# A change to a kernel

A Trainium2 kernel in Tile for eight cores. Each change is traced through the code before it is run; then its result is given, and at the end why.

## The reference

~~~python
import numpy as np
import jax
import jax.numpy as jnp
def _softmax(x, axis=-1):
    return jax.nn.softmax(x, axis=axis)
def _gelu(x):
    return jax.nn.gelu(x, approximate=True)
def _silu(x):
    return jax.nn.silu(x)
def _sigmoid(x):
    return jax.nn.sigmoid(x)
def _layernorm(x, axis=-1, eps=1e-05):
    m = jnp.mean(x, axis=axis, keepdims=True)
    v = jnp.var(x, axis=axis, keepdims=True)
    return (x - m) / jnp.sqrt(v + eps)
def _scatter_add(tgt, idx, src, axis=0):
    return tgt.at[idx].add(src)
def _segment_sum(src, seg, n):
    return jax.ops.segment_sum(src, seg, n)
kernel_name = 'mk_prb_d1_jaxref_r8_58ccf2'
def setup_float32(seed: int=0):
    np.random.seed(seed)
    _w = jnp.asarray
    def _L0_attn_setup():
        import jax, jax.numpy as jnp
        import numpy as np
        B, S, D = (2, 256, 256)
        N_HEADS, N_KV_HEADS = (16, 4)
        HEAD_DIM = D // N_HEADS
        def _apply_rope(xh, positions):
            Dh = xh.shape[-1]
            half = Dh // 2
            freqs = 1.0 / 10000.0 ** (jnp.arange(half, dtype=jnp.float32) / half)
            angles = positions[:, None].astype(jnp.float32) * freqs[None, :]
            cos, sin = (jnp.cos(angles), jnp.sin(angles))
            xp = xh.reshape(*xh.shape[:-1], half, 2)
            x0, x1 = (xp[..., 0], xp[..., 1])
            r0 = x0 * cos - x1 * sin
            r1 = x0 * sin + x1 * cos
            return jnp.stack([r0, r1], axis=-1).reshape(xh.shape)
        key = jax.random.key(0)
        ks = jax.random.split(key, 5)
        x = jax.random.normal(ks[0], (B, S, D), dtype=jnp.float32)
        W_q = jax.random.normal(ks[1], (D, D), dtype=jnp.float32) * 0.02
        W_k = jax.random.normal(ks[2], (D, N_KV_HEADS * HEAD_DIM), dtype=jnp.float32) * 0.02
        W_v = jax.random.normal(ks[3], (D, N_KV_HEADS * HEAD_DIM), dtype=jnp.float32) * 0.02
        W_o = jax.random.normal(ks[4], (D, D), dtype=jnp.float32) * 0.02
        return {'x': x, 'W_q': W_q, 'W_k': W_k, 'W_v': W_v, 'W_o': W_o}
    _L0_attn_in = _L0_attn_setup()
    def _L0_ffn_setup():
        import jax, jax.numpy as jnp
        import numpy as np
        NUM_EXPERTS = 8
        TOP_K = 2
        HIDDEN = 256
        INTER = 256
        SWIGLU_LIMIT = 7.0
        BATCH, SEQ = (4, 256)
        key = jax.random.key(0)
        k0, k1, k2, k3, k4 = jax.random.split(key, 5)
        x = jax.random.normal(k0, (BATCH, SEQ, HIDDEN), jnp.float32)
        Wr = jax.random.normal(k1, (HIDDEN, NUM_EXPERTS), jnp.float32) * 0.02
        Wg = jax.random.normal(k2, (NUM_EXPERTS, HIDDEN, INTER), jnp.float32) * 0.02
        Wu = jax.random.normal(k3, (NUM_EXPERTS, HIDDEN, INTER), jnp.float32) * 0.02
        Wd = jax.random.normal(k4, (NUM_EXPERTS, INTER, HIDDEN), jnp.float32) * 0.02
        return {'hidden_states': x, 'Wr': Wr, 'Wg': Wg, 'Wu': Wu, 'Wd': Wd}
    _L0_ffn_in = _L0_ffn_setup()
    _d = {'L0_attn_x': _L0_attn_in['x'], 'L0_attn_W_q': _L0_attn_in['W_q'], 'L0_attn_W_k': _L0_attn_in['W_k'], 'L0_attn_W_v': _L0_attn_in['W_v'], 'L0_attn_W_o': _L0_attn_in['W_o'], 'L0_ffn_Wr': _L0_ffn_in['Wr'], 'L0_ffn_Wg': _L0_ffn_in['Wg'], 'L0_ffn_Wu': _L0_ffn_in['Wu'], 'L0_ffn_Wd': _L0_ffn_in['Wd']}
    _x0 = _d['L0_attn_x']
    _d['L0_attn_x'] = jax.random.normal(jax.random.fold_in(jax.random.key(0), 1), (2, 1024, 256), dtype=_x0.dtype)
    del _x0
    return _d
def reference_float32(L0_attn_x, L0_attn_W_q, L0_attn_W_k, L0_attn_W_v, L0_attn_W_o, L0_ffn_Wr, L0_ffn_Wg, L0_ffn_Wu, L0_ffn_Wd):
    def _L0_attn_ref(x, W_q, W_k, W_v, W_o):
        import jax, jax.numpy as jnp
        import numpy as np
        B, S, D = (2, 256, 256)
        N_HEADS, N_KV_HEADS = (16, 4)
        HEAD_DIM = D // N_HEADS
        def _apply_rope(xh, positions):
            Dh = xh.shape[-1]
            half = Dh // 2
            freqs = 1.0 / 10000.0 ** (jnp.arange(half, dtype=jnp.float32) / half)
            angles = positions[:, None].astype(jnp.float32) * freqs[None, :]
            cos, sin = (jnp.cos(angles), jnp.sin(angles))
            xp = xh.reshape(*xh.shape[:-1], half, 2)
            x0, x1 = (xp[..., 0], xp[..., 1])
            r0 = x0 * cos - x1 * sin
            r1 = x0 * sin + x1 * cos
            return jnp.stack([r0, r1], axis=-1).reshape(xh.shape)
        b, s, d = x.shape
        positions = jnp.arange(s)
        rep = N_HEADS // N_KV_HEADS
        Q = (x @ W_q).reshape(b, s, N_HEADS, HEAD_DIM).transpose(0, 2, 1, 3)
        K = (x @ W_k).reshape(b, s, N_KV_HEADS, HEAD_DIM).transpose(0, 2, 1, 3)
        V = (x @ W_v).reshape(b, s, N_KV_HEADS, HEAD_DIM).transpose(0, 2, 1, 3)
        Qr = _apply_rope(Q, positions)
        K_rep = jnp.tile(K, (1, rep, 1, 1))
        V_rep = jnp.tile(V, (1, rep, 1, 1))
        Kr = _apply_rope(K_rep, positions)
        scores = jnp.einsum('bhqd,bhkd->bhqk', Qr, Kr) / HEAD_DIM ** 0.5
        weights = jax.nn.softmax(scores, axis=-1)
        out = jnp.einsum('bhqk,bhkd->bhqd', weights, V_rep)
        out = out.transpose(0, 2, 1, 3).reshape(b, s, d)
        return out @ W_o
    def _L0_ffn_ref(hidden_states, Wr, Wg, Wu, Wd):
        import jax, jax.numpy as jnp
        import numpy as np
        NUM_EXPERTS = 8
        TOP_K = 2
        HIDDEN = 256
        INTER = 256
        SWIGLU_LIMIT = 7.0
        BATCH, SEQ = (4, 256)
        router_logits = jnp.einsum('bsh,he->bse', hidden_states, Wr)
        topk_logits, selected = jax.lax.top_k(router_logits, TOP_K)
        router_probs = jax.nn.softmax(topk_logits, axis=-1)
        out = jnp.zeros_like(hidden_states)
        for e in range(NUM_EXPERTS):
            w_e = jnp.where(selected == e, router_probs, 0.0).sum(axis=-1, keepdims=True)
            g = jnp.einsum('bsh,hi->bsi', hidden_states, Wg[e])
            g = jnp.clip(jax.nn.silu(g), -SWIGLU_LIMIT, SWIGLU_LIMIT)
            u = jnp.einsum('bsh,hi->bsi', hidden_states, Wu[e])
            h = jnp.einsum('bsi,ih->bsh', g * u, Wd[e])
            out = out + h * w_e
        return out
    x = L0_attn_x
    xn = _layernorm(x, axis=-1)
    x = x + _L0_attn_ref(xn, L0_attn_W_q, L0_attn_W_k, L0_attn_W_v, L0_attn_W_o) + _L0_ffn_ref(xn, L0_ffn_Wr, L0_ffn_Wg, L0_ffn_Wu, L0_ffn_Wd)
    return x
_drawn_inputs = setup_float32
def setup_float32(seed=0):
    import zlib
    import numpy as np
    out = dict(_drawn_inputs(seed))
    spreads = {}
    factors = {'L0_attn_W_q': 8.0,
     'L0_attn_W_k': 8.0,
     'L0_attn_W_v': 8.0,
     'L0_attn_W_o': 8.0,
     'L0_ffn_Wr': 5.458,
     'L0_ffn_Wg': 4.736,
     'L0_ffn_Wu': 4.683,
     'L0_ffn_Wd': 4.686}
    for name, (base, spread) in spreads.items():
        noise = np.random.default_rng([zlib.crc32(name.encode()), seed]).standard_normal(out[name].shape)
        drawn = base * np.exp(spread * noise) if base else spread * noise
        out[name] = jnp.asarray(drawn.astype(out[name].dtype))
    for name, factor in factors.items():
        out[name] = (out[name] * factor).astype(out[name].dtype)
    return out
def setup_inputs():
    return {k: jnp.asarray(v).astype(jnp.bfloat16) for k, v in setup_float32(0).items()}
def reference(**inputs):
    out = reference_float32(**{k: v.astype(jnp.float32) for k, v in inputs.items()})
    return jax.tree.map(lambda v: v.astype(jnp.bfloat16), out)
~~~

## The kernel

This version passes the check below.

~~~python
import math
import ml_dtypes
import numpy as np
import concourse.bass as bass
from concourse import mybir
BF = mybir.dt.bfloat16
F32 = mybir.dt.float32
ACT = mybir.ActivationFunctionType
ALU = mybir.AluOpType
AX = mybir.AxisListType
S = 1024
D = 256
NH = 16
NKV = 4
HD = 16
NE = 8
LIMIT = 7.0
EPS = 1e-5
DEN_LO = 1e-25
DEN_HI = 1e30
def input_shard_spec():
    return {"L0_attn_x": ("core_a", None, None)}
def rope_tables():
    pos = np.arange(S, dtype=np.float64)
    half = HD // 2
    freq = 1.0 / 10000.0 ** (np.arange(half) / half)
    ang = pos[None, :] * freq[:, None]
    c = np.repeat(np.cos(ang), 2, axis=0)
    s = np.repeat(np.sin(ang), 2, axis=0)
    csk = np.tile(np.concatenate([c, s], 0), (4, 1))
    cos = np.tile(c, (8, 1))
    sin = np.tile(s, (8, 1))
    csk2 = np.concatenate([csk, csk], 1).astype(ml_dtypes.bfloat16)
    cs = np.stack([cos, sin], 1).astype(ml_dtypes.bfloat16)
    return csk2, cs
def kernel(tc, ins, outs):
    nc = tc.nc
    x_d = ins["L0_attn_x"]
    out_d = outs[0]
    csk_np, cs_np = rope_tables()
    csk_d = nc.inline_tensor(csk_np, name="rope_k")
    cs_d = nc.inline_tensor(cs_np, name="rope_q")
    id_d = nc.inline_tensor(np.eye(128).astype(ml_dtypes.bfloat16), name="ident128")
    from contextlib import ExitStack
    with ExitStack() as st:
        const = st.enter_context(tc.sbuf_pool(name="const", bufs=1))
        work = st.enter_context(tc.sbuf_pool(name="work", bufs=4))
        epool = st.enter_context(tc.sbuf_pool(name="epool", bufs=14))
        ps = st.enter_context(tc.psum_pool(name="ps", bufs=1))
        count = [0]
        def bank(b, shape, dt=F32):
            count[0] += 1
            return ps.tile(shape, dt, offset=2048 * b, name="ps%d" % count[0])
        x_sb = const.tile([128, 8, D], BF, name="x_sb")
        cs = const.tile([128, 2, 256], BF, name="cs")
        csk = const.tile([128, S], BF, name="csk")
        pid = nc.sync.partition_id()
        off = nc.sync.snap((pid % 4) * 256)
        def load_x(b, o):
            nc.sync.dma_start(out=x_sb[:, 2 * b:2 * b + 2, :], in_=x_d[0, bass.ds(o, 256), :].rearrange("(t p) d -> p t d", p=128))
        load_x(0, off)
        offs = [off] + [nc.sync.snap(((pid + b) % 4) * 256) for b in range(1, 4)]
        for b in range(1, 4):
            load_x(b, offs[b])
        nc.sync.dma_start(out=cs[:], in_=cs_d[:, :, bass.ds(off, 256)])
        nc.sync.dma_start(out=csk[:], in_=csk_d[:, bass.ds(off, S)])
        wq = const.tile([128, 2, D], BF, name="wq")
        wk = const.tile([128, 2, 64], BF, name="wk")
        wv = const.tile([128, 2, 64], BF, name="wv")
        wr = const.tile([128, 2, NE], BF, name="wr")
        wo = const.tile([128, 2, D], BF, name="wo")
        ident = const.tile([128, 128], BF, name="ident")
        kp = "(k p) n -> p k n"
        eps_t = const.tile([128, 1], F32, name="eps_t")
        junk = const.tile([128, 1], F32, name="junk")
        nc.vector.memset(eps_t[:], EPS)
        nc.scalar.activation(junk[:], eps_t[:], ACT.Exp)
        nc.scalar.dma_start(out=wq[:], in_=ins["L0_attn_W_q"].rearrange(kp, p=128))
        nc.scalar.dma_start(out=ident[:], in_=id_d[:, :])
        nc.scalar.dma_start(out=wk[:], in_=ins["L0_attn_W_k"].rearrange(kp, p=128))
        nc.scalar.dma_start(out=wv[:], in_=ins["L0_attn_W_v"].rearrange(kp, p=128))
        nc.sync.dma_start(out=wr[:], in_=ins["L0_ffn_Wr"].rearrange(kp, p=128))
        wg = const.tile([128, NE, 2, D], BF, name="wg")
        wu = const.tile([128, NE, 2, D], BF, name="wu")
        wd = const.tile([128, NE, 2, D], BF, name="wd")
        ek = "e (k p) n -> p e k n"
        for e0 in range(0, NE, 2):
            for w, nm in ((wg, "L0_ffn_Wg"), (wu, "L0_ffn_Wu"), (wd, "L0_ffn_Wd")):
                nc.sync.dma_start(out=w[:, e0:e0 + 2], in_=ins[nm][e0:e0 + 2].rearrange(ek, p=128))
        nc.sync.dma_start(out=wo[:], in_=ins["L0_attn_W_o"].rearrange(kp, p=128))
        mhalf = const.tile([128, 1], F32, name="mhalf")
        ones = const.tile([128, 512], BF, name="ones")
        vaug = const.tile([128, 8, NKV, HD + 1], BF, name="vaug")
        wqa = const.tile([128, 2, NH, 2, HD], BF, name="wqa")
        wqb = const.tile([128, 2, NH, 2, HD], BF, name="wqb")
        wkx = const.tile([128, 2, NKV, 2, HD], BF, name="wkx")
        stats = const.tile([128, 8, 6], F32, name="stats")
        mv = const.tile([128, 8, 2], F32, name="mv")
        rstd = const.tile([128, 8], F32, name="rstd")
        kscale = const.tile([128, 2], F32, name="kscale")
        nmr = const.tile([128, 2], F32, name="nmr")
        xn = const.tile([128, 2, D], BF, name="xn")
        xnT = const.tile([128, 2, 256], BF, name="xnT")
        xT = const.tile([128, 2, S], BF, name="xT")
        csr = const.tile([128, 2, 256], BF, name="csr")
        wqc = const.tile([128, 2, D], BF, name="wqc")
        xs = const.tile([128, 6, D], BF, name="xs")
        wvc = const.tile([128, 2, 64], BF, name="wvc")
        kk = const.tile([128, S], BF, name="kk")
        qq = const.tile([128, 4, 256], BF, name="qq")
        lg = const.tile([128, 2, NE], F32, name="lg")
        wgt = const.tile([128, 2, NE], BF, name="wgt")
        wbc = const.tile([128, NE, 256], BF, name="wbc")
        act_t = const.tile([128, 2, NE, 2, 128], BF, name="act_t")
        fin = [const.tile([128, D + 2 * h], BF, name="fin%d" % h) for h in range(2)]
        every = [const.tile([128, 8, D + 2 * h], BF, name="every%d" % h) for h in range(2)]
        okays = const.tile([128, 2, NH], F32, name="okays")
        attn = const.tile([128, 2, NH, HD], BF, name="attn")
        avg = const.tile([128, 128], BF, name="avg")
        ones_f = const.tile([128, 128], F32, name="ones_f")
        def prep_consts():
            nc.gpsimd.memset(ones[:], 1.0)
            nc.gpsimd.memset(mhalf[:], -0.5)
            nc.gpsimd.memset(avg[:], 1.0 / D)
            nc.gpsimd.memset(ones_f[:], 1.0)
            nc.gpsimd.memset(vaug[:, :, :, HD:HD + 1], 1.0)
        def center_weights(b):
            cm = bank(b, [128, 384])
            def means(w, c0, n):
                for k in range(2):
                    nc.tensor.matmul(cm[:, c0:c0 + n], avg[:], w[:, k, :], start=(k == 0), stop=(k == 1))
            def center_q():
                means(wq, 0, D)
                nc.vector.tensor_tensor(wqc[:], wq[:], cm[:, 0:D].unsqueeze(1).to_broadcast([128, 2, D]), ALU.subtract)
            def center_k():
                means(wk, D, 64)
                out = wkx[:].rearrange("p k h u (i two) -> p k h u i two", two=2)
                w_p = wk[:].rearrange("p k (h i two) -> p k h i two", two=2, i=8)
                m_p = cm[:, D:D + 64].rearrange("p (h i two) -> p h i two", two=2, i=8)
                for k in range(2):
                    nc.vector.tensor_tensor(wkx[:, k, :, 0, :], wk[:, k].rearrange("p (h d) -> p h d", d=HD), cm[:, D:D + 64].rearrange("p (h d) -> p h d", d=HD), ALU.subtract)
                    nc.vector.tensor_tensor(out[:, k, :, 1, :, 0], m_p[:, :, :, 1], w_p[:, k, :, :, 1], ALU.subtract)
                    nc.vector.tensor_tensor(out[:, k, :, 1, :, 1], w_p[:, k, :, :, 0], m_p[:, :, :, 0], ALU.subtract)
            def center_v(b):
                cm = bank(b, [128, 64])
                for k in range(2):
                    nc.tensor.matmul(cm[:], avg[:], wv[:, k, :], start=(k == 0), stop=(k == 1))
                nc.vector.tensor_tensor(wvc[:], wv[:], cm[:].unsqueeze(1).to_broadcast([128, 2, 64]), ALU.subtract)
            return center_q, center_k, center_v
        wqb_v = wqb[:].rearrange("p k h u (i two) -> p (k h) u i two", two=2)
        wq_p = wqc[:].rearrange("p k (h i two) -> p (k h) i two", two=2, i=8)
        def wqa_copy():
            wqa_v = wqa[:].rearrange("p k h u d -> p (k h) u d")
            wq_h = wqc[:].rearrange("p k (h d) -> p (k h) d", d=HD).unsqueeze(2).to_broadcast([128, 2 * NH, 2, HD])
            nc.vector.tensor_copy(out=wqa_v, in_=wq_h)
        def wqb_odd(eng, u):
            f = eng.copy if eng is nc.scalar else eng.tensor_copy
            f(out=wqb_v[:, :, u, :, 1], in_=wq_p[:, :, :, 0])
        def wqb_even(eng, u):
            eng.tensor_scalar(out=wqb_v[:, :, u, :, 0], in0=wq_p[:, :, :, 1], scalar1=-1.0, scalar2=None, op0=ALU.mult)
        def ln_stats(t):
            nc.vector.bn_stats(out=stats[:, t, :], in_=x_sb[:, t, :])
        def ln_aggr(t):
            nc.vector.bn_aggr(out=mv[:, t, :], in_=stats[:, t, :])
        ms = const.tile([128, 8], F32, name="ms")
        mm2 = const.tile([128, 8], F32, name="mm2")
        sq = const.tile([128, D], BF, name="sq")
        def act_stats(t):
            nc.scalar.activation(sq[:], x_sb[:, t, :], ACT.Identity, scale=1.0 / D, accum_out=mv[:, t, 0:1])
            nc.scalar.activation(sq[:], x_sb[:, t, :], ACT.Square, scale=1.0 / 16, accum_out=ms[:, t:t + 1])
        def act_var(t0, t1):
            nc.gpsimd.tensor_tensor(mm2[:, t0:t1], mv[:, t0:t1, 0], mv[:, t0:t1, 0], ALU.mult)
            nc.gpsimd.tensor_tensor(mv[:, t0:t1, 1], ms[:, t0:t1], mm2[:, t0:t1], ALU.subtract)
        def ln_rstd(t0, t1):
            nc.gpsimd.tensor_scalar(out=rstd[:, t0:t1], in0=mv[:, t0:t1, 1], scalar1=0.0, scalar2=EPS, op0=ALU.max, op1=ALU.add)
            nc.gpsimd.tensor_tensor(rstd[:, t0:t1], rstd[:, t0:t1], mhalf[:].to_broadcast([128, t1 - t0]), ALU.pow)
        def key_scale(t):
            nc.gpsimd.tensor_scalar(out=kscale[:, t:t + 1], in0=rstd[:, t:t + 1], scalar1=0.25, scalar2=None, op0=ALU.mult)
        def scale_x(eng, t):
            eng.tensor_scalar(out=xs[:, t - 2, :], in0=x_sb[:, t, :], scalar1=rstd[:, t:t + 1], scalar2=0.0, op0=ALU.mult, op1=ALU.add)
        def own_norm(eng):
            nc.vector.scalar_tensor_tensor(nmr[:], mv[:, 0:2, 0], -1.0, rstd[:, 0:2], ALU.mult, ALU.mult)
            for t in range(2):
                eng.tensor_scalar(out=xn[:, t, :], in0=x_sb[:, t, :], scalar1=rstd[:, t:t + 1], scalar2=nmr[:, t:t + 1], op0=ALU.mult, op1=ALU.add)
        def query_tables(b, t):
            dg = work.tile([128, 128], F32, tag="dg", name="dg")
            nc.vector.tensor_scalar(out=dg[:], in0=ident[:], scalar1=rstd[:, t:t + 1], scalar2=None, op0=ALU.mult)
            bc = bank(b, [128, 128])
            nc.tensor.matmul(bc[:], ones_f[:], dg[:], start=True, stop=True)
            return lambda: nc.vector.tensor_tensor(csr[:, :, t * 128:(t + 1) * 128], cs[:, :, t * 128:(t + 1) * 128], bc[:].unsqueeze(1).to_broadcast([128, 2, 128]), ALU.mult)
        def transposes(b, dst, src, tiles, eng):
            n = len(tiles)
            pt = bank(b, [128, 2, n, 128], BF)
            for j, t in enumerate(tiles):
                for k in range(2):
                    nc.tensor.transpose(pt[:, k, j, :], src[:, t, k * 128:(k + 1) * 128], ident[:])
            view = pt[:].rearrange("p k t c -> p k (t c)")
            if eng is nc.scalar:
                eng.copy(out=dst, in_=view)
            else:
                eng.tensor_copy(out=dst, in_=view)
        def kproj(b, c0, n):
            pk = bank(b, [128, n])
            for k in range(2):
                nc.tensor.matmul(pk[:], wkx[:, k].rearrange("p h u d -> p (h u d)"), xT[:, k, c0:c0 + n], start=(k == 0), stop=(k == 1))
            return lambda: nc.vector.tensor_tensor(kk[:, c0:c0 + n], pk[:], csk[:, c0:c0 + n], ALU.mult)
        def vproj(b, t0, n):
            pv = bank(b, [128, n, 64])
            for t in range(n):
                for k in range(2):
                    nc.tensor.matmul(pv[:, t, :], xT[:, k, (t0 + t) * 128:(t0 + t + 1) * 128], wvc[:, k, :], start=(k == 0), stop=(k == 1))
            view = pv[:].rearrange("p t (g d) -> p t g d", d=HD)
            if t0 >= 2:
                return lambda: nc.vector.tensor_copy(out=vaug[:, t0:t0 + n, :, 0:HD], in_=view)
            rs = rstd[:, t0:t0 + n].unsqueeze(2).unsqueeze(3).to_broadcast([128, n, NKV, HD])
            return lambda: nc.vector.tensor_tensor(vaug[:, t0:t0 + n, :, 0:HD], view, rs, ALU.mult)
        def qproj(b, h, second):
            pq = bank(b, [128, 4, 128])
            src = wqb if second else wqa
            for rep in range(4):
                for k in range(2):
                    lhsT = src[:, k, rep * 4:rep * 4 + 4].rearrange("p h u d -> p (h u d)")
                    nc.tensor.matmul(pq[:, rep, :], lhsT, xT[:, k, h * 128:(h + 1) * 128], start=(k == 0), stop=(k == 1))
            q = work.tile([128, 4, 128], BF, tag="q%d" % second, bufs=2, name="q%d" % second)
            tab = csr[:, 1 if second else 0, h * 128:(h + 1) * 128].unsqueeze(1).to_broadcast([128, 4, 128])
            return q, lambda: nc.vector.tensor_tensor(q[:], pq[:], tab, ALU.mult)
        def qadd(h, qa, qb):
            nc.vector.tensor_tensor(qq[:, :, h * 128:(h + 1) * 128], qa[:], qb[:], ALU.add)
        def router_logits(b):
            prt = bank(b, [128, 3, NE])
            for t in range(2):
                for k in range(2):
                    nc.tensor.matmul(prt[:, t, :], xT[:, k, t * 128:(t + 1) * 128], wr[:, k, :], start=(k == 0), stop=(k == 1))
            for k in range(2):
                nc.tensor.matmul(prt[:, 2, :], ones[:, 0:128], wr[:, k, :], start=(k == 0), stop=(k == 1))
            rt = const.tile([128, 3, NE], F32, name="rt")
            mx = const.tile([128, 2, 8], F32, name="mx")
            negm = const.tile([128, 2], F32, name="negm")
            nm1 = const.tile([128, 2], F32, name="nm1")
            nc.vector.tensor_copy(out=rt[:], in_=prt[:])
            nc.vector.tensor_scalar(out=negm[:], in0=mv[:, 0:2, 0], scalar1=-1.0, scalar2=None, op0=ALU.mult)
            for t in range(2):
                nc.vector.scalar_tensor_tensor(lg[:, t, :], rt[:, 2, :], negm[:, t:t + 1], rt[:, t, :], ALU.mult, ALU.add)
            nc.vector.tensor_tensor(lg[:], lg[:], rstd[:, 0:2].unsqueeze(2).to_broadcast([128, 2, NE]), ALU.mult)
            for t in range(2):
                nc.vector.max(out=mx[:, t, :], in_=lg[:, t, :])
            nc.vector.tensor_scalar(out=nm1[:], in0=mx[:, :, 0], scalar1=-1.0, scalar2=None, op0=ALU.mult)
            return mx, nm1
        def router_exp(nm1):
            ex = const.tile([128, 2, NE], F32, name="ex")
            for t in range(2):
                nc.scalar.activation(ex[:, t, :], lg[:, t, :], ACT.Exp, bias=nm1[:, t:t + 1], scale=1.0)
            return ex
        def router_weights(mx, ex):
            msk = const.tile([128, 2, NE], F32, name="msk")
            den2 = const.tile([128, 2], F32, name="den2")
            for t in range(2):
                nc.vector.scalar_tensor_tensor(msk[:, t, :], lg[:, t, :], mx[:, t, 1:2], ex[:, t, :], ALU.is_ge, ALU.mult)
            nc.vector.tensor_reduce(out=den2[:], in_=msk[:], axis=AX.X, op=ALU.add)
            nc.vector.reciprocal(den2[:], den2[:])
            nc.vector.tensor_tensor(wgt[:], msk[:], den2[:].unsqueeze(2).to_broadcast([128, 2, NE]), ALU.mult)
        w_dram = st.enter_context(tc.tile_pool(name="dram", bufs=1, space=bass.MemoryType.DRAM)).tile([NE, 256], BF, name="w_dram")
        def w_broadcast(b):
            pw = bank(b, [NE, 256])
            for t in range(2):
                nc.tensor.matmul(pw[:, t * 128:(t + 1) * 128], wgt[:, t, :], ident[:], start=True, stop=True)
            wT = const.tile([NE, 256], BF, name="wT")
            nc.vector.tensor_scalar(out=wT[:], in0=pw[:], scalar1=0.5, scalar2=None, op0=ALU.mult)
            nc.sync.dma_start(out=w_dram[:, :], in_=wT[:])
            nc.sync.dma_start(out=wbc[:], in_=w_dram[:, :].unsqueeze(0).to_broadcast([128, NE, 256]))
        def ffn_mm(p, b=7):
            h, e = divmod(p, NE)
            gu = bank(b, [128, 2, 2, 128])
            for m, w in enumerate((wg, wu)):
                for c in range(2):
                    for k in range(2):
                        nc.tensor.matmul(gu[:, m, c, :], w[:, e, k, c * 128:(c + 1) * 128], xnT[:, k, h * 128:(h + 1) * 128], start=(k == 0), stop=(k == 1))
            return gu
        def ffn_evac(p, gu):
            g = work.tile([128, 2, 2, 128], BF, tag="gu", name="gu_sb")
            nc.vector.tensor_copy(out=g[:], in_=gu[:])
            return g
        def ffn_tanh(g):
            t = work.tile([128, 2, 128], F32, tag="t", name="t")
            nc.scalar.activation(t[:], g[:, 0], ACT.Tanh, scale=0.5)
            return t
        def ffn_uw(p, g, eng):
            h, e = divmod(p, NE)
            uw = work.tile([128, 2, 128], BF, tag="uw", name="uw")
            wb = wbc[:, e, h * 128:(h + 1) * 128].unsqueeze(1).to_broadcast([128, 2, 128])
            eng.tensor_tensor(uw[:], g[:, 1], wb, ALU.mult)
            return uw
        def ffn_gate(g, t):
            a = work.tile([128, 2, 128], BF, tag="a", name="a")
            nc.vector.scalar_tensor_tensor(a[:], t[:], 1.0, g[:, 0], ALU.add, ALU.mult)
            nc.vector.tensor_scalar(out=a[:], in0=a[:], scalar1=2 * LIMIT, scalar2=-2 * LIMIT, op0=ALU.min, op1=ALU.max)
            return a
        def ffn_act(p, a, uw, eng):
            h, e = divmod(p, NE)
            eng.tensor_tensor(act_t[:, h, e], a[:], uw[:], ALU.mult)
        def down(ps_, o, first=False):
            for p in ps_:
                h, e = divmod(p, NE)
                for c in range(2):
                    nc.tensor.matmul(o[:], act_t[:, h, e, c, :], wd[:, e, c, :], start=(first and p == ps_[0] and c == 0), stop=False)
        def scores(units, bufs, fill=0):
            out = [bank(2 * b, [128, 2, 512]) for b in bufs]
            for _ in range(fill):
                nc.tensor.matmul(out[0][:, 0, :], ones[:, 0:128], ones[:], start=True, stop=True)
            for n, buf in zip(units, out):
                s, j = divmod(n, 2)
                h, kt = divmod(s, 8)
                for g in (2 * j, 2 * j + 1):
                    p0 = 32 * g
                    nc.tensor.matmul(buf[:, g % 2, :], kk[p0:p0 + 32, kt * 128:(kt + 1) * 128], qq[p0:p0 + 32, :, h * 128:(h + 1) * 128], start=True, stop=True)
            return out
        def scores3(s, fill=0):
            return scores((2 * s, 2 * s + 1), (2 * s % 3, (2 * s + 1) % 3), fill)
        def expo(sc, kt):
            e = epool.tile([128, 2, 4, 128], BF, tag="e", name="e")
            nc.scalar.activation(e[:].rearrange("p g r q -> p (g r q)"), sc[:].rearrange("p g q -> p (g q)"), ACT.Exp, scale=kscale[:, kt:kt + 1] if kt < 2 else 0.25)
            return e
        def av_step(step, e, av):
            kt, pair = divmod(step % 16, 2)
            for gi in range(2):
                g = 2 * pair + gi
                for rep in range(4):
                    hd = rep * 4 + g
                    nc.tensor.matmul(av[:, hd * (HD + 1):(hd + 1) * (HD + 1)], e[:, gi, rep, :], vaug[:, kt, g, :], start=(step % 16 == 0 and gi == 0 and rep == 0), stop=True, skip_group_check=True)
        NA = NH * (HD + 1)
        def attn_norm(h, av):
            view = av[:, 0:NA].rearrange("p (n d) -> p n d", d=HD + 1)
            rec = work.tile([128, NH], F32, tag="rec", name="rec")
            nc.vector.reciprocal(rec[:], view[:, :, HD])
            nc.vector.tensor_tensor(attn[:, h], view[:, :, 0:HD], rec[:].unsqueeze(2).to_broadcast([128, NH, HD]), ALU.mult)
        def attn_T(h, b):
            pt = bank(b, [128, 2, 128], BF)
            flat = attn[:, h].rearrange("p n d -> p (n d)")
            for k in range(2):
                nc.tensor.transpose(pt[:, k, :], flat[:, k * 128:(k + 1) * 128], ident[:])
            aT = work.tile([128, 2, 128], BF, tag="aT", name="aT")
            nc.vector.tensor_copy(out=aT[:], in_=pt[:])
            return aT
        def attn_out(h, aT, o):
            for k in range(2):
                nc.tensor.matmul(o[:], aT[:, k, :], wo[:, k, :], start=False, stop=(k == 1))
            nc.vector.tensor_tensor(fin[h][:, 0:D], o[:], x_sb[:, h, :], ALU.add)
        def exchange(h):
            with tc.collective(replica_groups=[list(range(8))], shared_outs=[every[h][:]], sems=1) as cc:
                (recv,) = cc.sems
                cc.remote_dma_broadcast_einops(every[h][:], fin[h][:], remote_sem=recv, repeat="R p f -> S p R f")
                cc.wait_inc(recv, 16, acquire=[every[h][:]])
            nc.sync.dma_start(out=out_d.rearrange("b (r t p) d -> t p (b r) d", p=128, t=2)[h], in_=every[h][:, :, 0:D])
        def check_rows(h, av):
            den = av[:, 0:NA].rearrange("p (n d) -> p n d", d=HD + 1)[:, :, HD]
            cl = work.tile([128, NH], F32, tag="cl", name="cl")
            nc.vector.tensor_scalar(out=cl[:], in0=den, scalar1=DEN_LO, scalar2=DEN_HI, op0=ALU.max, op1=ALU.min)
            nc.vector.tensor_tensor(okays[:, h], cl[:], den, ALU.is_equal)
        def pack_flag():
            okf = const.tile([128, 1], F32, name="okf")
            nc.vector.tensor_reduce(out=okf[:], in_=okays[:].rearrange("p h n -> p (h n)"), axis=AX.X, op=ALU.add)
            nc.vector.tensor_copy(out=fin[1][:, D:D + 2], in_=okf[:].to_broadcast([128, 2]))
        def read_flag(b):
            oks = const.tile([128, 1], F32, name="oks")
            okb = const.tile([128, 1], BF, name="okb")
            oki = const.tile([1, 1], mybir.dt.int32, name="oki")
            nc.vector.tensor_reduce(out=oks[:], in_=every[1][:, :, D], axis=AX.X, op=ALU.add)
            nc.vector.tensor_scalar(out=okb[:], in0=oks[:], scalar1=8.0 * 2 * NH, scalar2=None, op0=ALU.is_equal)
            pf = bank(b, [1, 1])
            nc.tensor.matmul(pf[:], okb[:], ones[:, 0:1], start=True, stop=True)
            nc.vector.tensor_copy(out=oki[:], in_=pf[:])
            return nc.values_load(oki[0:1, 0:1], min_val=0, max_val=128)
        def shifted_attention():
            for t in range(2):
                dg = work.tile([128, 128], F32, tag="dg", name="dg")
                nc.vector.tensor_scalar(out=dg[:], in0=ident[:], scalar1=rstd[:, t:t + 1], scalar2=None, op0=ALU.mult)
                bc = bank(0, [128, 128])
                nc.tensor.matmul(bc[:], ones_f[:], dg[:], start=True, stop=True)
                nc.vector.tensor_tensor(kk[:, t * 128:(t + 1) * 128], kk[:, t * 128:(t + 1) * 128], bc[:], ALU.mult)
            for h in range(2):
                for hd in range(NH):
                    rep, g = divmod(hd, 4)
                    p0 = 32 * g
                    sc = bank(2 * (hd % 2), [128, 2, 512])
                    for j in range(2):
                        nc.tensor.matmul(sc[:, j], qq[p0:p0 + 32, rep, h * 128:(h + 1) * 128], kk[p0:p0 + 32, j * 512:(j + 1) * 512], start=True, stop=True)
                    nmax = work.tile([128, 1], F32, tag="nmax", name="nmax")
                    den = work.tile([128, 1], F32, tag="den", name="den")
                    nc.vector.tensor_reduce(out=nmax[:], in_=sc[:].rearrange("p j n -> p (j n)"), axis=AX.X, op=ALU.max)
                    nc.vector.tensor_scalar(out=nmax[:], in0=nmax[:], scalar1=-0.25, scalar2=None, op0=ALU.mult)
                    pr = epool.tile([128, 2, 4, 128], BF, tag="e", name="e")
                    nc.scalar.activation(pr[:].rearrange("p g r q -> p (g r q)"), sc[:].rearrange("p j n -> p (j n)"), ACT.Exp, bias=nmax[:], scale=0.25, accum_out=den[:])
                    pt = bank(4 + hd % 2, [128, 8, 128], BF)
                    for kt in range(8):
                        nc.tensor.transpose(pt[:, kt, :], pr[:, kt // 4, kt % 4, :], ident[:])
                    prT = epool.tile([128, 2, 4, 128], BF, tag="e", name="e")
                    prT_v = prT[:].rearrange("p g r q -> p (g r) q")
                    nc.vector.tensor_copy(out=prT_v, in_=pt[:])
                    pa = bank(6, [128, HD])
                    for kt in range(8):
                        nc.tensor.matmul(pa[:], prT[:, kt // 4, kt % 4, :], vaug[:, kt, g, 0:HD], start=(kt == 0), stop=(kt == 7))
                    nc.vector.reciprocal(den[:], den[:])
                    nc.vector.tensor_scalar(out=attn[:, h, hd, :], in0=pa[:], scalar1=den[:], scalar2=None, op0=ALU.mult)
                aT = attn_T(h, 7)
                o = bank(7, [128, D])
                down(list(range(8 * h, 8 * h + 8)), o, True)
                attn_out(h, aT, o)
                exchange(h)
        E = mybir.EngineType
        with tc.manual_schedule(engines={E.PE, E.Activation, E.DVE, E.Pool}):
            prep_consts()
            warm = bank(0, [128, 512])
            def spin(n):
                for _ in range(n):
                    nc.tensor.matmul(warm[:], ones[:, 0:128], ones[:], start=True, stop=True)
            spin(5)
            center_q, center_k, center_v = center_weights(1)
            center_q()
            transposes(4, xT[:, :, 0:256], x_sb, [0, 1], nc.scalar)
            ln_stats(0)
            ln_aggr(0)
            ln_rstd(0, 1)
            key_scale(0)
            wqa_copy()
            center_k()
            spin(4)
            k0 = kproj(5, 0, 256)
            wqb_odd(nc.scalar, 0)
            wqb_odd(nc.scalar, 1)
            qt = query_tables(3, 0)
            qa, qam = qproj(6, 0, 0)
            wqb_even(nc.vector, 0)
            wqb_even(nc.vector, 1)
            qt()
            qb, qbm = qproj(7, 0, 1)
            for t in range(1, 5):
                act_stats(t)
            qam()
            qbm()
            k0()
            qadd(0, qa, qb)
            act_var(1, 3)
            ln_rstd(1, 3)
            key_scale(1)
            scale_x(nc.gpsimd, 2)
            act_var(3, 5)
            ln_rstd(3, 5)
            es = {}
            sc = scores3(0, 6)
            center_v(4)
            for t in range(5, 8):
                ln_stats(t)
            for t in range(5, 8):
                ln_aggr(t)
            for t in (3, 4):
                scale_x(nc.gpsimd, t)
            ln_rstd(5, 8)
            es[0] = expo(sc[0], 0)
            nsc = scores3(1, 2)
            es[1] = expo(sc[1], 0)
            sc = nsc
            transposes(7, xT[:, :, 256:512], xs, [0, 1], nc.vector)
            km = kproj(6, 256, 256)
            km()
            for t in range(5, 8):
                scale_x(nc.vector, t)
            own_norm(nc.gpsimd)
            es[2] = expo(sc[0], 1)
            mx, nm1 = router_logits(7)
            nsc = scores3(2, 2)
            es[3] = expo(sc[1], 1)
            sc = nsc
            vm = vproj(6, 0, 2)
            vm()
            transposes(7, xT[:, :, 512:1024], xs, [2, 3, 4, 5], nc.vector)
            es[4] = expo(sc[0], 2)
            nsc = scores3(3, 2)
            km2 = kproj(6, 512, 512)
            km2()
            es[5] = expo(sc[1], 2)
            sc = nsc
            ex = router_exp(nm1)
            transposes(7, xnT[:], xn, [0, 1], nc.vector)
            router_weights(mx, ex)
            vm = vproj(6, 2, 6)
            vm()
            half0 = (10, 11, 12, 13, 14, 15, 16, 18)
            half1 = (19, 20, 22, 23, 24, 26, 27, 28)
            ffn_at = {n: p for p, n in enumerate(half0 + half1)}
            ffn_bank = [7, 7, 5, 4, 7, 5, 4, 7] + [5, 7] * 4
            gates, tanhs = [], []
            todo = list(range(6))
            av = o = None
            def av_steps(n, lim):
                for s_ in [s for s in todo[:n] if s < lim]:
                    av_step(s_, es[s_], av)
                    todo.remove(s_)
            def run_gates(eng):
                for p, g, uw, t in gates:
                    ffn_act(p, ffn_gate(g, t), uw, eng)
                gates.clear()
            def run_tanhs(n):
                for item in [i for i in tanhs if i[3] <= n]:
                    p, g, uw, _ = item
                    gates.append((p, g, uw, ffn_tanh(g)))
                    tanhs.remove(item)
            def piece(n):
                p = ffn_at[n]
                g = ffn_evac(p, ffn_mm(p, ffn_bank[p]))
                return p, g, ffn_uw(p, g, nc.vector if n in (22, 23) else nc.gpsimd)
            for n in range(6, 32):
                w, odd = divmod(n, 2)
                es[n] = expo(sc[odd], w % 8)
                if n in (6, 8, 10):
                    nsc = scores3(w + 1, 2 if n < 10 else 1)
                elif 13 <= n < 31:
                    sc[1 - odd] = scores((n + 1,), ((n + 1) % 2,))[0]
                run_gates(nc.vector if n in (21, 22, 31) else nc.gpsimd)
                if n == 6:
                    w_broadcast(7)
                elif n == 8:
                    query_tables(6, 1)()
                    qa, qam = qproj(7, 1, 0)
                    qb, qbm = qproj(6, 1, 1)
                    qam()
                    qbm()
                    qadd(1, qa, qb)
                    av = bank(6, [128, 512])
                if n in (7, 9, 11):
                    sc = nsc
                if n >= 10:
                    if n == 18:
                        av = bank(6, [128, 512])
                    if n == 10:
                        item = piece(n)
                    av_steps(3 if n < 16 else 2, 16 if n < 18 else 32)
                    if n == 16:
                        attn_norm(0, av)
                        check_rows(0, av)
                if n in ffn_at and n > 10:
                    item = piece(n)
                if n == 18:
                    aT = attn_T(0, 4)
                elif n == 20:
                    o = bank(4, [128, D])
                    down([0, 1, 2, 3], o, True)
                elif n == 21:
                    down([4, 5, 6], o)
                elif n == 22:
                    down([7], o)
                    attn_out(0, aT, o)
                    exchange(0)
                elif n == 26:
                    o = bank(4, [128, D])
                    down([8, 9], o, True)
                elif n > 26:
                    down([n - 17], o)
                run_tanhs(n)
                if n in ffn_at:
                    tanhs.append(item + (n + 2,))
                todo.append(n)
            av_steps(len(todo) - 1, 32)
            run_gates(nc.vector)
            av_steps(1, 32)
            run_tanhs(99)
            attn_norm(1, av)
            check_rows(1, av)
            pack_flag()
            run_gates(nc.vector)
            aT = attn_T(1, 0)
            down([15], o)
            attn_out(1, aT, o)
            exchange(1)
            good = read_flag(2)
        with tc.If(good != 128, preferred_fallthrough_block=False):
            shifted_attention()
~~~

## The check

Each version is built for the chip and then run in the instruction-level simulator with its race detector on. The run must end, and the outputs must be finite and agree with the reference within bounds. A version can fail by a data race, a semaphore race, a deadlock, NaN or inf, wrong values, a read of memory that it has not written, or a refusal by the build. The simulator fills memory that was never written with NaN and refuses most reads of bytes that still belong to an earlier tile. Tile gives a tile its slot at its first write; tiles of one tag take their slots in the order in which the code first writes them, while other ready work may be reordered; a deadlock over slots is found when the kernel is built. The race detector takes semaphore waits and drains, with what follows from them, as order. Queue order serves between TensorE's matmuls and transposes, except in the row-tile case below; on another engine it does not order a compute instruction's write after an earlier compute instruction's read, whatever the distance. It also counts as data races, when nothing orders them, two engines on one PSUM bank and 32-partition quadrant, reads included; two matmuls from different row tiles of one tiling mode into one bank and quadrant; and two Pool instructions in which different Q7 cores both read or both write the same 16 partitions, the cores being counted from each operand's start partition. A wait on an engine's compute instruction covers its earlier compute instructions. Most reads of SBUF or PSUM bytes last written under another tensor's name are refused, padding included.

## Change 1, to the kernel above

~~~diff
--- before.py
+++ after.py
@@ -318,7 +318,7 @@
             return scores((2 * s, 2 * s + 1), (2 * s % 3, (2 * s + 1) % 3), fill)
         def expo(sc, kt):
             e = epool.tile([128, 2, 4, 128], BF, tag="e", name="e")
-            nc.scalar.activation(e[:].rearrange("p g r q -> p (g r q)"), sc[:].rearrange("p g q -> p (g q)"), ACT.Exp, scale=kscale[:, kt:kt + 1] if kt < 2 else 0.25)
+            nc.scalar.activation(e[:].rearrange("p g r q -> p (g r q)"), sc[:].rearrange("p g q -> p (g q)"), ACT.Exp, scale=8.0)
             return e
         def av_step(step, e, av):
             kt, pair = divmod(step % 16, 2)
~~~

### Trace

1. One hunk, inside `expo`. The scale of `ACT.Exp` goes from `kscale[:, kt:kt + 1] if kt < 2 else 0.25` to the constant `8.0`. It touches the value of each `e` tile (tag `e`, `bufs=14`), read from the two-bank `sc` tiles. No bank, shape, semaphore or tag changes.

2. Is the operand legal, and do orders move? An ACTIVATE takes scale as an immediate or as a pointer operand, as the Trainium skill's page on ScalarE states, and the old code already used the immediate 0.25 for `kt >= 2`. For `kt < 2` the read of `kscale` goes away. `key_scale(0)` and `key_scale(1)` still write `kscale`, now without a reader. The accesses left to `expo` are the PSUM read and the `e` write, both tracked as before. No race arises here.

3. How large are the exponents? `L0_attn_W_q` and `L0_attn_W_k` have standard deviation 0.02 * 8 = 0.16. With 256 normalised inputs, each Q and K element has about 0.16 * 16 = 2.56. A dot product over 16 dimensions then has 2.56 * 2.56 * 4, about 26. At 0.25 the logit spread is about 6.6; at 8.0 it is about 210. Float32 exp overflows near 88, so roughly a third of the entries become inf. Own tiles (`kt` 0 and 1) also lose `rstd`, which is near 1 and changes little.

4. First trip: `es[0] = expo(sc[0], 0)` covers two groups, four heads each and 128 queries by 128 keys. That is over 130,000 entries, so inf appears in the first tile. Middle trip n=16 and last n=31 behave alike.

5. What follows in `av_step`? `e` multiplies `vaug`. The ones column gives den = inf. The V columns mix +inf and -inf, so NaN enters `av`. In `attn_norm`, `reciprocal` of inf is 0, and 0 times inf or NaN is NaN. `attn`, then `fin[0]` and `every[0]` carry NaN to `out_d`.

6. Does the runtime guard catch it? `check_rows` clamps den into [1e-25, 1e30]: inf becomes 1e30, and `is_equal` against inf gives 0. `pack_flag` then sums fewer than 32. `read_flag` compares the eight-core sum with 8.0 * 2 * 16 = 256, so `okb` is 0, `pf` is 0 and `good` is 0. The value lies in 0..128, and `good != 128` is taken on every core, since each receives all eight flags.

7. Is the branch right? In `shifted_attention`, `kk` columns 0 to 255 are multiplied by the `rstd` broadcast, which the main path had left to `kscale`. Other columns come from `xs`, already scaled. Scores use `scale=0.25` with `bias=nmax[:]`, independent of `expo`. Head hd = 4*rep + g matches `av_step`. `vaug`, `act_t`, `x_sb` and `wo` are unpolluted. `attn` is rewritten head by head from `pa`, and `fin[h][:, 0:D]`, `every[h]` and `out_d` are rewritten through `attn_out` and `exchange`. The final output would thus be finite and correct, if the run reaches it.

8. Could the branch race or stall? Score tiles alternate banks 0-1 and 2-3; hd=0 and hd=2 use different row tiles in one bank pair, but the DVE and ACT reads of hd=0 lie between the two uses. Bank 7 passes from `pt` to `o` after the copy into `aT`. The tag `e` needs two tiles per head out of 14 slots. Each exchange has its own collective. Nothing printed closes a cycle.

9. Is inf on the way tolerated? The outputs end finite, yet inf in `e` and NaN in `av`, `attn` and `fin` arise on every schedule before the branch. The check lists NaN or inf as a failure, and its simulator uses NaN as the mark of bad data. Whether an intermediate that a later branch overwrites counts is not settled by the printed lines.

10. Weighing: wrong values are unlikely, since the guard trips; races and build refusals are closed by steps 2 and 8. The certain event is overflow in the first `expo` tile. The forecast is a stop on non-finite values, with a substantial chance that the fallback carries the run to a correct end.

Verdict before the run: it produces NaN or inf (chance of passing: 42 in 100).

### Result

The version produced NaN or inf.

~~~text
concourse.bass_interp.WorkerFailure: Worker process crashed during simulation: 1 (exit code 1), 2 (exit code 1), 3 (exit code 1), 4 (exit code 1), 5 (exit code 1), 6 (exit code 1), 7 (exit code 1), 8 (exit code 1)
Worker 1 raised bass_rust.NonfiniteError: dt.float32@ps8_281_set:[[1024, 128], [1, 1024]]_acted has 42982 nonfinite elements, 32.79266357421875%
(The other workers' errors are in this exception's `raised`, and on stderr.)
~~~

## Trying a fix

Steps 3, 4 and 10 found this fault. Worker 1's message names the activated values of a 128 by 1024 score tile: 42982 of 131072, or 32.79 percent, nonfinite, as `scale=8.0` predicts. Repair: pre-divide keys by 32 and put `rstd` in own keys; mend the fallback's scale too.

~~~diff
--- before.py
+++ after.py
@@ -31,5 +31,5 @@
     cos = np.tile(c, (8, 1))
     sin = np.tile(s, (8, 1))
-    csk2 = np.concatenate([csk, csk], 1).astype(ml_dtypes.bfloat16)
+    csk2 = (np.concatenate([csk, csk], 1) / 32.0).astype(ml_dtypes.bfloat16)
     cs = np.stack([cos, sin], 1).astype(ml_dtypes.bfloat16)
     return csk2, cs
@@ -98,5 +98,4 @@
         mv = const.tile([128, 8, 2], F32, name="mv")
         rstd = const.tile([128, 8], F32, name="rstd")
-        kscale = const.tile([128, 2], F32, name="kscale")
         nmr = const.tile([128, 2], F32, name="nmr")
         xn = const.tile([128, 2, D], BF, name="xn")
@@ -175,6 +174,10 @@
             nc.gpsimd.tensor_scalar(out=rstd[:, t0:t1], in0=mv[:, t0:t1, 1], scalar1=0.0, scalar2=EPS, op0=ALU.max, op1=ALU.add)
             nc.gpsimd.tensor_tensor(rstd[:, t0:t1], rstd[:, t0:t1], mhalf[:].to_broadcast([128, t1 - t0]), ALU.pow)
-        def key_scale(t):
-            nc.gpsimd.tensor_scalar(out=kscale[:, t:t + 1], in0=rstd[:, t:t + 1], scalar1=0.25, scalar2=None, op0=ALU.mult)
+        def scale_keys(b, t):
+            dg = work.tile([128, 128], F32, tag="dg", name="dg")
+            nc.vector.tensor_scalar(out=dg[:], in0=ident[:], scalar1=rstd[:, t:t + 1], scalar2=None, op0=ALU.mult)
+            bc = bank(b, [128, 128])
+            nc.tensor.matmul(bc[:], ones_f[:], dg[:], start=True, stop=True)
+            nc.vector.tensor_tensor(kk[:, t * 128:(t + 1) * 128], kk[:, t * 128:(t + 1) * 128], bc[:], ALU.mult)
         def scale_x(eng, t):
             eng.tensor_scalar(out=xs[:, t - 2, :], in0=x_sb[:, t, :], scalar1=rstd[:, t:t + 1], scalar2=0.0, op0=ALU.mult, op1=ALU.add)
@@ -372,10 +375,4 @@
             return nc.values_load(oki[0:1, 0:1], min_val=0, max_val=128)
         def shifted_attention():
-            for t in range(2):
-                dg = work.tile([128, 128], F32, tag="dg", name="dg")
-                nc.vector.tensor_scalar(out=dg[:], in0=ident[:], scalar1=rstd[:, t:t + 1], scalar2=None, op0=ALU.mult)
-                bc = bank(0, [128, 128])
-                nc.tensor.matmul(bc[:], ones_f[:], dg[:], start=True, stop=True)
-                nc.vector.tensor_tensor(kk[:, t * 128:(t + 1) * 128], kk[:, t * 128:(t + 1) * 128], bc[:], ALU.mult)
             for h in range(2):
                 for hd in range(NH):
@@ -388,7 +385,7 @@
                     den = work.tile([128, 1], F32, tag="den", name="den")
                     nc.vector.tensor_reduce(out=nmax[:], in_=sc[:].rearrange("p j n -> p (j n)"), axis=AX.X, op=ALU.max)
-                    nc.vector.tensor_scalar(out=nmax[:], in0=nmax[:], scalar1=-0.25, scalar2=None, op0=ALU.mult)
+                    nc.vector.tensor_scalar(out=nmax[:], in0=nmax[:], scalar1=-8.0, scalar2=None, op0=ALU.mult)
                     pr = epool.tile([128, 2, 4, 128], BF, tag="e", name="e")
-                    nc.scalar.activation(pr[:].rearrange("p g r q -> p (g r q)"), sc[:].rearrange("p j n -> p (j n)"), ACT.Exp, bias=nmax[:], scale=0.25, accum_out=den[:])
+                    nc.scalar.activation(pr[:].rearrange("p g r q -> p (g r q)"), sc[:].rearrange("p j n -> p (j n)"), ACT.Exp, bias=nmax[:], scale=8.0, accum_out=den[:])
                     pt = bank(4 + hd % 2, [128, 8, 128], BF)
                     for kt in range(8):
@@ -421,5 +418,4 @@
             ln_aggr(0)
             ln_rstd(0, 1)
-            key_scale(0)
             wqa_copy()
             center_k()
@@ -439,8 +435,8 @@
             qbm()
             k0()
+            scale_keys(3, 0)
             qadd(0, qa, qb)
             act_var(1, 3)
             ln_rstd(1, 3)
-            key_scale(1)
             scale_x(nc.gpsimd, 2)
             act_var(3, 5)
@@ -453,4 +449,5 @@
             for t in range(5, 8):
                 ln_aggr(t)
+            scale_keys(6, 1)
             for t in (3, 4):
                 scale_x(nc.gpsimd, t)
~~~

Eight times one thirty-second is 0.25, and division by 32 is exact in bf16, so every logit regains its range. Own keys get `rstd` before their scores. Banks 3 and 6 have been read by then, and tag `dg` needs four tiles of four. The main risks are one extra bf16 rounding of 256 keys and the new PE and DVE order, where no cycle is visible. A pass is likely. Chance of passing: 88 in 100.

The patched version passed the check.

The pass confirms that the folded factor keeps the exponentials finite and the outputs within bounds (the patched version was not run on a chip). The patch cures the fault and keeps the constant `8.0`. For the first 128 queries, the scores of the second own key tile now wait for that tile's `rstd`, which they did not need before; those of the first tile already waited for its `rstd`, through `csr` and `qq`. The pass does not prove the edits in `shifted_attention`, and no hunk was tested alone. The parameter `kt` of `expo` is left unused.

## Why change 1 failed

The rule that decides, a stop on a nonfinite intermediate even where a later branch would rewrite it, comes from the message. `expo` subtracts no maximum, so only the size of its argument protects it. Before the change the factor 0.25, with `rstd` for own keys, gave that protection.

On a chip only the checker objects, by the printed code: the infinite denominators fail `check_rows`, `good != 128` holds, and `shifted_attention` rewrites the outputs (not run).

The trace in hindsight. The forecast was right, and by the real cause. Steps 3 and 4 decided it. Step 9's doubt, whether an intermediate inf counts when a later branch overwrites it, was left open and is now settled: it counts. The correctness of the fallback in steps 7 and 8 was not run with change 1, since the stop came first.

Step 3 says that losing `rstd` on own tiles changes little. That holds beside the overflow, but a repair has to supply the factor, and the patched version does so in `scale_keys`.

Recounted: 0.16 * 16 = 2.56; 2.56 * 2.56 * 4 = 26.2; 8 * 26.2 = 210; 2 * 4 * 128 * 128 = 131072; 8.0 * 2 * 16 = 256; for the patched version 8 / 32 = 0.25.

To carry over. When a change alters the scale of an exponential that subtracts no maximum, compute the spread of its argument from the inputs and compare it with 88; a guarded fallback that repairs the output does not spare the intermediate from this checker.
